# A change to a kernel

A Trainium2 kernel in raw Bass. Each change is traced through the code before it is run; then its result is given, and at the end why.

## The inputs

From the reference program:

~~~python
kernel_name = 'mk_xattn_ffn_d2_seqx_r4_53aaa3'
~~~

The reference program's inputs, by name, type and shape:

~~~text
x: float32 [4, 512, 256]
ctx_1024: float32 [4, 64, 256]
mask_1x1xSxS2_ik1: int32 [1, 1, 512, 64]
L0_xattn_tab_g: float32 [256]
L0_xattn_tab_b: float32 [256]
L0_xattn_vid_g: float32 [256]
L0_xattn_vid_b: float32 [256]
L0_xattn_Wq: float32 [256, 768]
L0_xattn_Wk: float32 [256, 768]
L0_xattn_Wv: float32 [256, 768]
L0_xattn_q_g: float32 [768]
L0_xattn_q_b: float32 [768]
L0_xattn_k_g: float32 [768]
L0_xattn_k_b: float32 [768]
L0_xattn_Wo: float32 [768, 256]
L0_xattn_bo: float32 [256]
L0_ffn_w1_w: float32 [1024, 256]
L0_ffn_w1_s: float32 [1024]
L0_ffn_w2_w: float32 [1024, 256]
L0_ffn_w2_s: float32 [1024]
L0_ffn_h1_w: float32 [1024, 1024]
L0_ffn_h1_s: float32 [1024]
L0_ffn_h2_w: float32 [1024, 1024]
L0_ffn_h2_s: float32 [1024]
L0_ffn_w3_w: float32 [256, 1024]
L0_ffn_w3_s: float32 [256]
L1_xattn_Wq: float32 [256, 256]
L1_xattn_bq: float32 [256]
L1_xattn_Wk: float32 [256, 256]
L1_xattn_bk: float32 [256]
L1_xattn_Wv: float32 [256, 256]
L1_xattn_bv: float32 [256]
L1_xattn_Wo: float32 [256, 256]
L1_xattn_bo: float32 [256]
L1_ffn_gate_w: float32 [256, 8]
L1_ffn_gate_b: float32 [8]
L1_ffn_w1: float32 [8, 256, 1024]
L1_ffn_b1: float32 [8, 1024]
L1_ffn_w2: float32 [8, 1024, 256]
L1_ffn_b2: float32 [8, 256]
~~~

## The kernel

This version passes the check below. Parts that the changes do not touch are left out, as marked.

~~~python
from contextlib import ExitStack
import numpy as np
import concourse.bass as bass
from concourse import mybir
F32 = mybir.dt.float32
F32R = mybir.dt.float32r
I32 = mybir.dt.int32
U32 = mybir.dt.uint32
ALU = mybir.AluOpType
ACT = mybir.ActivationFunctionType
AX = mybir.AxisListType
P = 128
B, S, D = 4, 512, 256
KEYS = 64
ROWS = B * KEYS
TT = S // P
NT = B * TT
KD = D // P
H0, DH0 = 12, 64
INNER = H0 * DH0
PAIRS = H0 // 2
HALF = INNER // 2
HP = H0 // 2
# ... lines 24 to 27 left out
HID = 1024
KH = HID // P
# ... lines 30 to 34 left out
for _name, _n in (("vid_g", KD), ("vid_b", KD), ("tab_g", KD), ("tab_b", KD), ("q_g", PAIRS), ("q_b", PAIRS),
                  ("k_g", PAIRS), ("k_b", PAIRS), ("bq", KD), ("bk", KD), ("w1_s", KH), ("w2_s", KH),
                  ("h1_s", KH), ("h2_s", KH)):
    COLS[_name] = NCOLS
    NCOLS += _n
ROW_AT, NROWS = {}, 0
for _name, _n in (("bo0", D), ("s3", D), ("bv", D), ("bo1", D), ("gate_b", E)):
    ROW_AT[_name] = NROWS
    NROWS += _n
CONST_AT, NCONST = {}, 0
for _name, _n in (("ident", P), ("before", P), ("ones", P), ("kmask", G1), ("vmask", TT * P), ("down", E),
# ... lines 46 to 53 stand in the diff
def after(eng, sem, turn, per_turn, n):
    eng.wait_ge(sem, turn * per_turn + (n + 1))
class Order:
    def __init__(self, eng, sem, turn=None, per_turn=0):
        self.eng, self.sem, self.turn, self.per_turn, self.n = eng, sem, turn, per_turn, 0
    def mark(self, ins):
        ins.then_inc(self.sem, 1)
        self.n += 1
    def join(self):
        if self.turn is None:
            self.eng.wait_ge(self.sem, self.n)
        else:
            after(self.eng, self.sem, self.turn, self.per_turn, self.n)
    def step(self, ins):
        self.mark(ins)
        self.join()
    def end(self):
        assert self.n == self.per_turn, (self.n, self.per_turn)
def build(nc, x, ctxt, mask, cols_d, rows_d, const_d, wk0_d, wv0_d, wq0_d, wo0_d, wk1_d, wv1_d, wq1_d, wo1_d,
          fw1_d, fw2_d, fh1_d, fh2_d, fw3_d, gate_w_d, ew1_d, eb1_d, ew2_d, eb2_d, sorted_x, sorted_y, ffn_copy, out):
    top = ExitStack()
    with top:
        base = -(-nc.sbuf_base // 128) * 128
        def at(name, shape, kb, dt=F32):
            return nc.alloc_sbuf_tensor_at(name, shape, dt, offset=base + int(kb * 1024))
        def sem(name):
            return top.enter_context(nc.semaphore(name))
        x_res = at("x_res", [P, NT, D], 0)
# ... lines 82 to 86 left out
        rstd = at("rstd", [P, NT], 21.4375)
# ... lines 88 to 94 left out
        head_sum = at("head_sum", [P, TT, H1], 26.5)
        k1T = at("k1T", [P, NG1, ROWS], 27)
        v1 = at("v1", [P, B, D], 29)
# ... lines 98 to 100 left out
        keep = at("keep", [P, TT, KEYS], 205.5)
        fill = at("fill", [P, TT, KEYS], 206.5)
        x_in = at("x_in", [P, TT, D], 199.5)
        fw1 = at("fw1", [P, KD, HID], 37.5)
        fw2 = at("fw2", [P, KD, HID], 45.5)
        fh1 = at("fh1", [P, KH, HID], 53.5)
        fw3 = at("fw3", [P, KH, D], 85.5)
        fh2 = at("fh2", [P, KH, HID], 93.5)
        v0 = at("v0", [P, B, INNER], 93.5)
        k0T = at("k0T", [P, PAIRS, ROWS], 105.5)
        wq0 = at("wq0", [P, KD, INNER], 111.5)
# ... lines 112 to 124 stand in the diff
        wv1 = at("wv1", [P, KD, D], 143.5)
        c_raw = at("c_raw", [P, 2, D], 145.5)
        ctx_norm = at("ctx_norm", [P, 2, D], 147.5)
        kvT = at("kvT", [P, KD, ROWS], 149.5)
        kvT2 = at("kvT2", [P, KD, B, 2, KEYS], 151.5)
        cT = at("cT", [P, KD, ROWS], 155.5)
        cT2 = at("cT2", [P, KD, B, 2, KEYS], 157.5)
        k_norm = at("k_norm", [P, 2, INNER], 161.5)
        mask_i = at("mask_i", [P, TT, KEYS], 167.5, I32)
        zeros = at("zeros", [P, D], 168.5)
        f_ha = [at("f_ha_" + n, [P, KH, S], kb, F32R) for n, kb in (("hi", 125.5), ("lo", 141.5))]
        f_hb = [at("f_hb_" + n, [P, KH, S], kb, F32R) for n, kb in (("hi", 157.5), ("lo", 173.5))]
        f_xT = [at("f_xT_" + n, [P, KD, S], kb, F32R) for n, kb in (("hi", 157.5), ("lo", 161.5))]
        f_raw = at("f_raw", [P, 3, S], 189.5)
        any_bits = at("any_bits", [P, KD * HID + KH * HID // 2 + KH * D // 2], 125.5, I32)
        f_tmp = at("f_tmp", [P, 2, D], 195.5)
        f_new = at("f_new", [P, 2, D], 197.5)
        c_tok = at("c_tok", [P, TT, H1, KEYS], 127.5)
        c_pT = at("c_pT", [P, PAIRS1, S], 143.5)
        c_xT = at("c_xT", [P, KD, S], 159.5)
        c_tmp = at("c_tmp", [P, 2, D], 163.5)
        k1_blocks = at("k1_blocks", [P, NG1, G1, KEYS], 181.5)
# ... lines 147 to 149 left out
        c_new = at("c_new", [P, 2, D], 197.5)
# ... lines 151 to 182 left out
        ps = top.enter_context(nc.psum_tensor("ps", [P, 8, 512], F32))
        def con(name, n):
            return const[:, CONST_AT[name]:CONST_AT[name] + n]
        def col(name, i=0):
            return cols[:, COLS[name] + i:COLS[name] + i + 1]
        def row(name, n=D):
            return rows[:, ROW_AT[name]:ROW_AT[name] + n]
        ident = con("ident", P)
        x_tiles = x.rearrange("b (j p) d -> p (b j) d", p=P)
        out_tiles = out.rearrange("b (j p) d -> p (b j) d", p=P)
        ld_small, ld_kv, ld_x, ld_attn, ld_ffn, ld_h2 = (sem(n) for n in (
            "ld_small", "ld_kv", "ld_x", "ld_attn", "ld_ffn", "ld_h2"))
        zero_filled, ffn_copied = sem("zero_filled"), sem("ffn_copied")
        loop_sems = []
# ... lines 197 to 206 stand in the diff
                                         "y_taken", "var", "norm", "dve"))
        f_bits_sum, f_bits_or, f_checked, f_check_own = (sem("f_" + n) for n in ("bits_sum", "bits_or", "checked",
                                                                                 "check_own"))
        c_tp_full, c_tp_out, c_q_full, c_q_out, c_s_full, c_s_taken, c_pv_full, c_pv_out, c_wo_full, c_wo_taken, \
            c_sub, c_exp, c_prob, c_blocks, c_var, c_norm, c_rows, c_dve = (loop_sem("c_" + n) for n in (
                "tp_full", "tp_out", "q_full", "q_out", "s_full", "s_taken", "pv_full", "pv_out", "wo_full",
                "wo_taken", "sub", "exp", "prob", "blocks", "var", "norm", "rows", "dve"))
        e_tp_full, e_xT, e_up_full, e_pre, e_h, e_ht_full, e_hT, e_down_full, e_y_out, e_y_free = (
            loop_sem("e_" + n) for n in ("tp_full", "xT", "up_full", "pre", "h", "ht_full", "hT", "down_full",
# ... lines 216 to 218 left out
        def moments(order, i, chunks):
            nc.vector.nop(nofuse=True)
            for c, chunk in enumerate(chunks):
                order.mark(nc.vector.bn_stats(stats[:, i, 6 * c:6 * c + 6], chunk))
            order.join()
            nc.vector.nop(nofuse=True)
            order.step(nc.vector.bn_aggr(mean_var[:, i, :], stats[:, i, 0:6 * len(chunks)]))
        def add_eps(i, n=1):
            return nc.vector.tensor_scalar_add(var_eps[:, i:i + n], mean_var[:, i:i + n, 1], EPS)
        def rstd_pow(i, n=1):
            return nc.gpsimd.tensor_tensor(rstd[:, i:i + n], var_eps[:, i:i + n], con("minus_half", n), ALU.pow)
        def center_scale(dst, src, i):
            return nc.vector.tensor_scalar(dst, src, mean_var[:, i, 0:1], rstd[:, i:i + 1], ALU.subtract, ALU.mult)
        p_var, p_rstd, p_cnorm, p_knorm, p_pe, p_act, p_v1, p_dve, p_zero = (sem("p_" + n) for n in (
            "var", "rstd", "cnorm", "knorm", "pe", "act", "v1", "dve", "zero"))
        with nc.Block() as block:
            @block.sync
            def _(sp):
# ... lines 237 to 240 left out
                for dst, src in ((wv0, wv0_d), (wk0, wk0_d), (wk1, wk1_d), (wv1, wv1_d)):
                    sp.dma_start(dst[:], src).then_inc(ld_kv, 16)
                sp.dma_start(mask_i[:], mask.rearrange("a b (j p) k -> p (a b j) k", p=P)).then_inc(ld_kv, 16)
                sp.dma_start(x_res[:], x_tiles).then_inc(ld_x, 16)
                for dst, src in ((wq0, wq0_d), (wo0, wo0_d), (wq1, wq1_d), (wo1, wo1_d), (gate_w, gate_w_d)):
                    sp.dma_start(dst[:], src).then_inc(ld_attn, 16)
                for dst, src in zip(ffn_copy, (fw1_d, fw2_d, fh1_d, fw3_d, fh2_d)):
                    sp.dma_start(dst, src).then_inc(ffn_copied, 16)
                sp.wait_ge(ffn_copied, 16 * 5)
                for dst, src in zip((fw1, fw2, fh1, fw3), ffn_copy):
                    sp.dma_start(dst[:], src).then_inc(ld_ffn, 16)
                sp.wait_ge(p_zero, 3)
                sp.dma_start(sorted_x.rearrange("(t p) d -> p t d", p=P),
                             zeros[:].unsqueeze(1).broadcast_to([P, MT, D])).then_inc(zero_filled, 16)
                sp.wait_ge(zero_filled, 16)
            @block.gpsimd
            def _(pool):
# ... lines 258 to 262 left out
                pool.memset(k0_blocks[:], 0.0).then_inc(p_zero, 1)
                pool.memset(v0_blocks[:], 0.0).then_inc(p_zero, 1)
                pool.wait_ge(ld_small, 64)
                for n, (i, m) in enumerate(((0, 2), (2, 1), (3, 1), (0, NT), (0, NT))):
                    pool.wait_ge(p_var, n + 1)
                    rstd_pow(i, m).then_inc(p_rstd, 1)
            @block.vector
            def _(dve):
# ... lines 271 to 274 left out
                add_eps(0, 2).then_inc(p_var, 1)
# ... lines 276 to 279 left out
                for i in range(2):
                    center_scale(ctx_norm[:, i, :], c_raw[:, i, :], i).then_inc(p_cnorm, 1)
# ... lines 282 to 285 left out
                for r in range(2):
                    dve.wait_ge(p_pe, 9 + r)
                    banks = [ps[:, 2 * r + h, 0:HALF] for h in range(2)]
                    moments(order, 2 + r, banks)
                    add_eps(2 + r).then_inc(p_var, 1)
                    dve.wait_ge(p_rstd, 2 + r)
                    center_scale(k_norm[:, r, :].rearrange("p (h n) -> p h n", h=2),
                                 ps[:, 2 * r:2 * r + 2, 0:HALF], 2 + r).then_inc(p_knorm, 1)
# ... lines 294 to 298 left out
                for n, src in ((0, x_res), (1, xn)):
# ... lines 300 to 305 left out
                    add_eps(0, NT).then_inc(p_var, 1)
# ... lines 307 to 360 left out
            def _(act):
                for n, (bank, one, two) in enumerate(((0, kvT, kvT2), (2, cT, cT2))):
                    for k in range(KD):
                        act.wait_ge(p_pe, 2 * n + k + 1)
                        src = ps[:, bank + k, 0:ROWS]
                        how = dict(scale=col("tab_g", k), bias=col("tab_b", k)) if n == 0 else {}
                        nc.scalar.activation(one[:, k, :], src, ACT.Identity, **how).then_inc(p_act, 1)
                        twice = src.rearrange("p (b s) -> p b s", b=B)
                        for half in range(2):
                            ins = nc.scalar.activation(two[:, k, :, half, :], twice, ACT.Identity, **how)
                        ins.then_inc(p_act, 1)
                for b in range(B):
                    act.wait_ge(p_pe, 5 + b)
                    nc.scalar.activation(v0[:, b, :].rearrange("p (h n) -> p h n", h=2),
                                         ps[:, 4 + 2 * (b % 2):6 + 2 * (b % 2), 0:HALF], ACT.Identity)\
                        .then_inc(p_act, 1)
                for o in range(NG1):
                    act.wait_ge(p_pe, 11 + o)
                    nc.scalar.activation(k1T[:, o, :], ps[:, 4 + 2 * o, 0:ROWS], ACT.Identity, bias=col("bk", o))\
                        .then_inc(p_act, 1)
                for g in range(PAIRS):
# ... lines 382 to 404 stand in the diff
            pool.tensor_copy(mean_all[:, bass.ts(turn, TT)], mean_var[:, 0:TT, 0]).then_inc(norm, 1)
        def normalise(pool, dst, batch, done, done_turn, per_turn, first):
            def wide(ap):
                return ap.unsqueeze(2).broadcast_to([P, TT, D])
            pool.nop(nofuse=True)
            pool.tensor_tensor(dst, x_res[:, bass.ts(batch, TT), :], wide(mean_all[:, bass.ts(batch, TT)]),
                               ALU.subtract).then_inc(done, 1)
# ... lines 412 to 544 stand in the diff
                        order.step(nc.vector.tensor_reduce(top_.rearrange("p (h n) -> p h n", h=2), banks, AX.X,
                                                           ALU.max))
                        for h in range(2):
                            ins = nc.vector.tensor_tensor(
                                a_tok[:, j, h * HALF:(h + 1) * HALF].rearrange("p (n k) -> p n k", k=KEYS),
                                banks[:, h], top_[:, h * HP:(h + 1) * HP].unsqueeze(2).broadcast_to([P, HP, KEYS]),
# ... lines 551 to 573 stand in the diff
            n -= RING
            if n < 0:
                after(pe, f_y_taken, turn, TT, 0)
            elif n < 2 * KH:
                after(pe, *((f_up_taken, turn, KH) if n % 2 else (f_act_out, turn, F_HID)), n // 2 + 1)
            elif n < 4 * KH:
                after(pe, f_act_out, turn, F_HID, KH + n - 2 * KH + 1)
            else:
                after(pe, f_y_taken, turn, TT, n - 4 * KH + 1)
        F_MM = 4 * KH + TT
        with nc.Block() as block:
            @block.sync
            def _(sp):
                sp.dma_start(fh2[:], ffn_copy[4]).then_inc(ld_h2, 16)
# ... lines 588 to 594 stand in the diff
            def _(pe):
                def product(exact, out, w, x, w_at, x_at, signal, swap=False, ready=None):
                    n = w.shape[1]
                    def passes(one_pass):
                        for k in range(n):
                            if ready is not None:
# ... lines 601 to 620 left out
                with pe.Fori(0, B) as i:
                    first = pe.value_load(inexact[0:1, 0:1])
# ... lines 623 to 648 left out
            def _(act):
                with act.Fori(0, B) as i:
                    for k in range(KD):
                        after(act, f_tp_full, i, KD, k + 1)
                        nc.scalar.activation(f_xT[0][:, k, :], ps[:, k, :], ACT.Identity).then_inc(f_x_hi, 1)
                    for m in range(F_HID):
# ... lines 655 to 658 left out
                        nc.scalar.activation(f_raw[:, m % 3, :], ps[:, ring_bank(n), :],
                                             ACT.Silu if m < KH else ACT.Gelu,
                                             scale=col(("w1_s", "h1_s", "h2_s")[m // KH], o)).then_inc(f_act_out, 1)
            @block.vector
            def _(dve):
                order = Order(dve, f_check_own)
                for c, weights in enumerate(((fw1, fw2, fh1, fw3), (fh2,))):
# ... lines 666 to 679 left out
                    order.step(nc.vector.tensor_scalar(any_bits[:, 0:used], any_bits[:, 0:used], 0xFFF, None,
                                                       ALU.bitwise_and))
                    nc.vector.tensor_reduce(weight_bits_f[:, c:c + 1], any_bits[:, 0:used], AX.X, ALU.max)\
# ... lines 683 to 685 left out
                with dve.Fori(0, B) as i:
                    order = Order(dve, f_dve, i, F_HID + 3 * TT)
# ... lines 688 to 691 left out
                    for m in range(F_HID):
                        o = m % KH
                        raw = f_raw[:, m % 3, :]
                        if m < KH:
                            after(dve, f_mm_full, i, F_MM, 2 * o + 2)
                            after(dve, f_act_out, i, F_HID, m + 1)
                            nc.vector.scalar_tensor_tensor(raw, ps[:, ring_bank(2 * o + 1), :], col("w2_s", o), raw,
                                                           ALU.mult, ALU.mult).then_inc(f_up_taken, 1)
                            after(dve, f_up_taken, i, KH, o + 1)
                        else:
                            after(dve, f_act_out, i, F_HID, m + 1)
# ... lines 703 to 710 stand in the diff
            @block.sync
            def _(sp):
                sp.dma_start(ew1[:], ew1_d.rearrange("e p k n -> p e k n")).then_inc(ld_ew, 16)
                sp.dma_start(ew2[:, 0:EARLY], ew2_d[0:EARLY].rearrange("e p k n -> p e k n")).then_inc(ld_ew, 16)
            @block.gpsimd
            def _(pool):
                pool.sem_inc(c_in, 2)
                with pool.Fori(0, B) as i:
                    after(pool, c_pv_full, i, NG1, 0)
                    pool.nop(nofuse=True)
                    for o in range(NG1):
                        pool.tensor_tensor(k1_blocks[:, o],
                                           k1T[:, o, bass.ts(i, KEYS)].unsqueeze(1).broadcast_to([P, G1, KEYS]),
                                           con("kmask", G1).unsqueeze(2).broadcast_to([P, G1, KEYS]), ALU.mult)\
                            .then_inc(c_blocks, 1)
                        pool.tensor_tensor(v1_blocks[:, o * TT:(o + 1) * TT, :],
# ... lines 727 to 733 stand in the diff
            @block.tensor
            def _(pe):
                with pe.Fori(0, B) as i:
                    after(pe, c_in, i, 2, 2)
                    after(pe, c_tp_out, i, C_TP, 0)
                    for k in range(KD):
                        for j in range(TT):
                            ins = nc.tensor.transpose(ps[:, k, j * P:(j + 1) * P], x_in[:, j, k * P:(k + 1) * P],
                                                      ident)
                        ins.then_inc(c_tp_full, 1)
                    after(pe, c_tp_out, i, C_TP, KD)
                    after(pe, c_wo_taken, i, TT, 0)
# ... lines 746 to 775 left out
                    for j in range(TT):
# ... lines 777 to 780 left out
                        ins.then_inc(c_wo_full, 1)
            @block.scalar
            def _(act):
                with act.Fori(0, B) as i:
                    for k in range(KD):
                        after(act, c_tp_full, i, C_TP, k + 1)
                        nc.scalar.activation(c_xT[:, k, :], ps[:, k, :], ACT.Identity).then_inc(c_tp_out, 1)
                    for o in range(NG1):
                        after(act, c_q_full, i, NG1, o + 1)
                        nc.scalar.activation(c_qT[:, o, :], ps[:, 6 + o, :], ACT.Identity, scale=DH1 ** -0.5,
                                             bias=scaled[:, 2 * PAIRS + o:2 * PAIRS + o + 1]).then_inc(c_q_out, 1)
# ... lines 792 to 794 left out
                    for g in range(PAIRS1):
                        after(act, c_tp_full, i, C_TP, KD + g + 1)
                        nc.scalar.activation(c_pT[:, g, :], ps[:, g % 2, :], ACT.Identity).then_inc(c_tp_out, 1)
                    for o in range(NG1):
                        after(act, c_pv_full, i, NG1, o + 1)
                        nc.scalar.activation(c_oT[:, o, :], ps[:, 6 + o, :], ACT.Identity).then_inc(c_pv_out, 1)
            @block.vector
            def _(dve):
                with dve.Fori(0, B) as i:
                    order = Order(dve, c_dve, i, 8 * TT)
                    def subtract_max(j):
                        after(dve, c_s_full, i, TT, j + 1)
                        mask_row = keep[:, j:j + 1, :].broadcast_to([P, G1, KEYS])
                        for o in range(NG1):
                            ins = nc.vector.tensor_tensor(
                                c_tok[:, j, o * G1:(o + 1) * G1, :],
                                ps[:, 2 + 2 * (j % 2) + o, :].rearrange("p (g k) -> p g k", k=KEYS), mask_row,
                                ALU.mult)
# ... lines 813 to 817 left out
                        order.step(nc.vector.tensor_tensor(c_tok[:, j], c_tok[:, j],
                                                           fill[:, j:j + 1, :].broadcast_to([P, H1, KEYS]), ALU.add))
                        top_ = head_max[:, j, :]
                        order.step(nc.vector.tensor_reduce(top_, c_tok[:, j], AX.X, ALU.max))
                        nc.vector.tensor_tensor(c_tok[:, j], c_tok[:, j],
                                                top_.unsqueeze(2).broadcast_to([P, H1, KEYS]), ALU.subtract)\
                            .then_inc(c_sub, 1)
                    def divide(j):
                        after(dve, c_exp, i, TT, j + 1)
                        sums = head_sum[:, j, :]
                        order.step(nc.vector.tensor_reduce(sums, c_tok[:, j], AX.X, ALU.add))
                        order.step(nc.vector.reciprocal(sums, sums))
                        nc.vector.tensor_tensor(c_tok[:, j], c_tok[:, j],
                                                sums.unsqueeze(2).broadcast_to([P, H1, KEYS]), ALU.mult)\
                            .then_inc(c_prob, 1)
                    subtract_max(0)
                    for j in range(TT):
# ... lines 835 to 842 stand in the diff
                             "scattered", "gathered", "combined", "stored"))
        with nc.Block() as block:
            @block.sync
            def _(sp):
                sp.dma_start(ew2[:, EARLY:E], ew2_d[EARLY:E].rearrange("e p k n -> p e k n")).then_inc(ld_ew, 16)
                sp.wait_ge(scattered, 16 * NT)
                sp.wait_ge(expert_ready, 1)
                with sp.Fori(0, MT // TURN) as i:
                    for u in range(TURN):
                        t = i * TURN + u
                        e = sp.value_load(expert[0:1, bass.ts(t, 1)], min_val=0, max_val=E - 1)
                        after(sp, e_y_out, i, TURN, u)
                        for dst, src in ((xs[:, u, :], sorted_x[bass.ts(t, P), :]),
                                         (eb1[:, u, :], eb1_d[bass.ts(e, 1), :].broadcast_to([P, HID])),
                                         (eb2[:, u, :], eb2_d[bass.ts(e, 1), :].broadcast_to([P, D]))):
                            sp.dma_start(dst, src).then_inc(e_loaded[u], 16)
                for b in range(B):
                    sp.wait_ge(combined, TT * (b + 1))
                    sp.dma_start(out_tiles[:, b * TT:(b + 1) * TT, :], x_res[:, b * TT:(b + 1) * TT, :])\
                        .then_inc(stored, 16)
                sp.wait_ge(stored, 16 * B)
            @block.gpsimd
            def _(pool):
# ... lines 866 to 869 left out
                with pool.Fori(0, MT // TURN) as i:
                    for u in range(TURN):
                        after(pool, e_y_out, i, TURN, TURN + u)
                        pool.dma_start(sorted_y[bass.ts(i * TURN + u, P), :], ys[:, u, :]).then_inc(e_stored, 16)
# ... lines 874 to 899 left out
                nc.tensor.matmul(ps[:, 3, 0:P], con("before", P), hot, start=True, stop=True).then_inc(g_mm, 1)
# ... lines 901 to 955 left out
            def _(act):
                for b in range(B):
                    for k in range(KD):
# ... lines 959 to 961 left out
                        nc.scalar.activation(g_xT[:, b % 2, k, :], ps[:, k, :], ACT.Identity).then_inc(g_out, 1)
                act.wait_ge(g_v, 1)
                nc.scalar.activation(g_e[:], g_e[:], ACT.Exp).then_inc(g_act, 1)
                with act.Fori(0, MT // TURN) as i:
                    for u in range(TURN):
                        for h in range(2):
                            after(act, e_pre, i, 2 * TURN, 2 * u + h + 1)
                            half = h_tok[:, u % 2, h * S:(h + 1) * S]
                            nc.scalar.activation(half, half, ACT.Gelu).then_inc(e_h, 1)
            @block.vector
            def _(dve):
# ... lines 973 to 975 left out
                dve.wait_ge(g_mm, B)
# ... lines 977 to 991 left out
                dve.wait_ge(g_mm, B + 2)
# ... lines 993 to 1024 left out
                def biased(i, v):
                    for h in range(2):
                        after(dve, e_up_full, i, 2 * TURN, 2 * v + h + 1)
                        nc.vector.tensor_tensor(h_tok[:, v % 2, h * S:(h + 1) * S], ps[:, 2 + 2 * (v % 2) + h, :],
                                                eb1[:, v % TURN, h * S:(h + 1) * S], ALU.add).then_inc(e_pre, 1)
                def tile(i, u, more=True):
# ... lines 1031 to 1040 left out
                    nc.vector.tensor_tensor(ys[:, u, :], ps[:, 1, 0:D], eb2[:, u, :], ALU.add).then_inc(e_y_out, 1)
# ... lines 1042 to 1049 left out
                for t in range(NT):
                    nc.vector.scalar_tensor_tensor(x_res[:, t, :], y_back[:, t, :], weight[:, t:t + 1], x_res[:, t, :],
                                                   ALU.mult, ALU.add).then_inc(combined, 1)
# ... lines 1053 to 1105 left out
~~~

## The check

Each version is built for the chip and then run in the instruction-level simulator with its race detector on. The run must end, and the outputs must be finite and agree with the reference within bounds. A version can fail by a data race, a semaphore race, a deadlock, NaN or inf, wrong values, a read of memory that it has not written, or a refusal by the build. The simulator fills memory that was never written with NaN and refuses most reads of bytes that still belong to an earlier tile.

## Change 1, to the kernel above

~~~diff
--- before.py
+++ after.py
@@ -46,8 +46,6 @@
                   ("full", NT), ("tile_no", MT), ("minus_half", NT)):
     CONST_AT[_name] = NCONST
     NCONST += _n
-A_TP = KD + 2 * PAIRS
-A_MM = 2 * TT
 C_TP = KD + PAIRS1
 F_HID = 3 * KH
 RING = 6
@@ -112,13 +110,14 @@
         wo0 = at("wo0", [P, PAIRS, D], 117.5)
         k0_blocks = at("k0_blocks", [P, PAIRS, P], 123.5)
         v0_blocks = at("v0_blocks", [P, PAIRS, P], 126.5)
-        a_tok = at("a_tok", [P, TT, INNER], 129.5)
+        a_q = at("a_q", [P, TT, INNER], 129.5)
+        a_tok = at("a_tok", [P, TT, INNER], 141.5)
         a_feat = at("a_feat", [P, PAIRS, S], 153.5)
         a_pT = at("a_pT", [P, PAIRS, S], 165.5)
         a_xT = at("a_xT", [P, KD, S], 177.5)
         a_tmp = at("a_tmp", [P, 2, D], 181.5)
         xn = at("xn", [P, NT, D], 183.5)
-        a_new = at("a_new", [P, 2, D], 149.5)
+        a_new = at("a_new", [P, 2, D], 203.5)
         wk0 = at("wk0", [P, KD, INNER], 129.5)
         wv0 = at("wv0", [P, KD, INNER], 135.5)
         wk1 = at("wk1", [P, KD, D], 141.5)
@@ -197,10 +196,12 @@
         def loop_sem(name):
             loop_sems.append(sem(name))
             return loop_sems[-1]
-        a_tp_full, a_tp_out, a_mm_full, a_mm_taken, a_pv_full, a_pv_out, a_wo_full, a_wo_taken, a_exp, a_prob, \
-            a_blocks, a_var, a_rstd, a_norm, a_dve = (loop_sem("a_" + n) for n in (
-                "tp_full", "tp_out", "mm_full", "mm_taken", "pv_full", "pv_out", "wo_full", "wo_taken", "exp",
-                "prob", "blocks", "var", "rstd", "norm", "dve"))
+        a_x_full, a_x_out, a_q_full, a_q_taken, a_qT_full, a_qT_out, a_s_full, a_s_taken, a_pT_full, a_pT_out, \
+            a_pv_full, a_pv_out, a_wo_full, a_wo_taken, a_exp, a_inv, a_prob, a_keys, a_values, a_q_var, a_q_rstd, \
+            a_var, a_norm, a_q_dve, a_s_dve, a_r_dve = (loop_sem("a_" + n) for n in (
+                "x_full", "x_out", "q_full", "q_taken", "qT_full", "qT_out", "s_full", "s_taken", "pT_full",
+                "pT_out", "pv_full", "pv_out", "wo_full", "wo_taken", "exp", "inv", "prob", "keys", "values",
+                "q_var", "q_rstd", "var", "norm", "q_dve", "s_dve", "r_dve"))
         a_in, f_in, c_in, a_kept, f_kept, c_kept = (loop_sem(n + m) for m in ("_in", "_kept") for n in "afc")
         f_tp_full, f_x_hi, f_x_lo, f_mm_full, f_act_out, f_up_taken, f_split, f_y_taken, f_var, f_norm, f_dve = (
             loop_sem("f_" + n) for n in ("tp_full", "x_hi", "x_lo", "mm_full", "act_out", "up_taken", "split",
@@ -382,23 +383,21 @@
                     act.wait_ge(p_pe, 17 + g)
                     nc.scalar.activation(k0T[:, g, :], ps[:, 4 + 2 * (g % 2), 0:ROWS], ACT.Identity,
                                          scale=col("k_g", g), bias=col("k_b", g)).then_inc(p_act, 1)
-        def add_residual(dve, order, turn, full, taken, var, kept, banks, tmp, new, scale=None, bias=None):
-            for j in range(TT):
-                after(dve, full[0], turn, full[1], full[2] + j + 1)
-                by, op = (bias, ALU.add) if scale is None else (scale, ALU.mult)
-                nc.vector.tensor_tensor(tmp[:, j % 2, :], ps[:, banks[j], 0:D], by, op).then_inc(taken[0], 1)
-                after(dve, taken[0], turn, taken[1], taken[2] + j + 1)
-                after(dve, kept, turn, TT, max(j - 1, 0))
-                order.step(nc.vector.tensor_tensor(
-                    new[:, j % 2, :], x_res[:, bass.ts(turn * TT + j, 1), :].rearrange("p a d -> p (a d)"),
-                    tmp[:, j % 2, :], ALU.add))
-                moments(order, j, [new[:, j % 2, :]])
-                add_eps(j).then_inc(var, 1)
-        def keep_rows(pool, turn, var, per_turn, first, kept, new, norm):
-            for j in range(TT):
-                after(pool, var, turn, per_turn, first + j + 1)
-                pool.tensor_copy(x_res[:, bass.ts(turn * TT + j, 1), :], new[:, j % 2:j % 2 + 1, :])\
-                    .then_inc(kept, 1)
+        def residual_tile(dve, order, turn, j, full, taken, var, kept, bank, tmp, new, scale=None, bias=None):
+            after(dve, full[0], turn, full[1], full[2] + j + 1)
+            by, op = (bias, ALU.add) if scale is None else (scale, ALU.mult)
+            nc.vector.tensor_tensor(tmp[:, j % 2, :], ps[:, bank, 0:D], by, op).then_inc(taken, 1)
+            after(dve, taken, turn, TT, j + 1)
+            after(dve, kept, turn, TT, max(j - 1, 0))
+            order.step(nc.vector.tensor_tensor(
+                new[:, j % 2, :], x_res[:, bass.ts(turn * TT + j, 1), :].rearrange("p a d -> p (a d)"),
+                tmp[:, j % 2, :], ALU.add))
+            moments(order, j, [new[:, j % 2, :]])
+            add_eps(j).then_inc(var, 1)
+        def keep_tile(pool, turn, j, var, kept, new):
+            after(pool, var, turn, TT, j + 1)
+            pool.tensor_copy(x_res[:, bass.ts(turn * TT + j, 1), :], new[:, j % 2:j % 2 + 1, :]).then_inc(kept, 1)
+        def keep_moments(pool, turn, norm):
             pool.nop(nofuse=True)
             nc.gpsimd.tensor_tensor(rstd_all[:, bass.ts(turn, TT)], var_eps[:, 0:TT], con("minus_half", TT),
                                     ALU.pow).then_inc(norm, 1)
@@ -412,133 +411,200 @@
             after(pool, done, done_turn, per_turn, first + 1)
             pool.nop(nofuse=True)
             pool.tensor_tensor(dst, dst, wide(rstd_all[:, bass.ts(batch, TT)]), ALU.mult).then_inc(done, 1)
-        A_DVE = TT * 3 + TT * 4 + TT * 3
         with nc.Block() as block:
             @block.gpsimd
             def _(pool):
-                with pool.Fori(0, B) as i:
-                    after(pool, a_tp_full, i, A_TP, 0)
-                    pool.tensor_copy(x_in[:], xn[:, bass.ts(i, TT), :]).then_inc(a_in, 1)
-                    after(pool, a_pv_full, i, PAIRS, 0)
-                    after(pool, a_in, i, 1, 1)
+                def rows_in(b, n):
+                    after(pool, a_x_full, n, KD, 0)
+                    after(pool, a_in, n, 1, 0)
+                    pool.tensor_copy(x_in[:], xn[:, bass.ts(b, TT), :]).then_inc(a_in, 1)
+                def keys(b):
+                    after(pool, a_s_full, b, TT, 0)
                     for h in range(2):
                         half = slice(h * DH0, (h + 1) * DH0)
-                        if h:
-                            after(pool, a_blocks, i, 4, 2)
-                        pool.tensor_copy(k0_blocks[half, :, half], k0T[half, :, bass.ts(i, KEYS)])\
-                            .then_inc(a_blocks, 1)
-                        after(pool, a_blocks, i, 4, 2 * h + 1)
+                        after(pool, a_keys, b, 2, h)
+                        pool.tensor_copy(k0_blocks[half, :, half], k0T[half, :, bass.ts(b, KEYS)])\
+                            .then_inc(a_keys, 1)
+                    after(pool, a_keys, b, 2, 2)
+                def values(b):
+                    after(pool, a_pv_full, b, PAIRS, 0)
+                    for h in range(2):
+                        half = slice(h * DH0, (h + 1) * DH0)
+                        after(pool, a_values, b, 2, h)
                         pool.tensor_copy(v0_blocks[half, :, half],
-                                         v0[half, bass.ts(i, 1), :].rearrange("p a (g c) -> p (a g) c", g=PAIRS)[
-                                             :, :, half]).then_inc(a_blocks, 1)
-                    after(pool, a_blocks, i, 4, 4)
-                    for j in range(TT):
-                        after(pool, a_var, i, 2 * TT, j + 1)
-                        rstd_pow(TT + j).then_inc(a_rstd, 1)
-                    keep_rows(pool, i, a_var, 2 * TT, TT, a_kept, a_new, a_norm)
+                                         v0[half, bass.ts(b, 1), :].rearrange("p a (g c) -> p (a g) c", g=PAIRS)[
+                                             :, :, half]).then_inc(a_values, 1)
+                    after(pool, a_values, b, 2, 2)
+                def q_rstd(b):
+                    for j in range(TT):
+                        after(pool, a_q_var, b, TT, j + 1)
+                        rstd_pow(TT + j).then_inc(a_q_rstd, 1)
+                def divide(b, j):
+                    after(pool, a_inv, b, TT, j + 1)
+                    heads = a_tok[:, j, :].rearrange("p (n k) -> p n k", k=KEYS)
+                    nc.gpsimd.tensor_tensor(
+                        heads, heads, head_sum[:, j, 0:H0].unsqueeze(2).broadcast_to([P, H0, KEYS]), ALU.mult)\
+                        .then_inc(a_prob, 1)
+                def turn(b, first=False, last=False):
+                    values(b)
+                    for j in range(TT):
+                        divide(b, j)
+                        if j and not first:
+                            keep_tile(pool, b - 1, j - 1, a_var, a_kept, a_new)
+                    if not first:
+                        keep_tile(pool, b - 1, TT - 1, a_var, a_kept, a_new)
+                        keep_moments(pool, b - 1, a_norm)
+                    if not last:
+                        q_rstd(b + 1)
+                        keys(b + 1)
+                        rows_in((b + 2) % B, b + 2)
+                rows_in(0, 0)
+                keys(0)
+                q_rstd(0)
+                rows_in(1, 1)
+                turn(0, first=True)
+                with pool.Fori(1, B - 1) as i:
+                    turn(i)
+                turn(B - 1, last=True)
+                for j in range(TT):
+                    keep_tile(pool, B - 1, j, a_var, a_kept, a_new)
+                keep_moments(pool, B - 1, a_norm)
                 pool.wait_ge(a_norm, 2 * B + 1)
+                pool.wait_ge(a_in, B + 2)
                 normalise(pool, x_in[:], 0, f_in, 0, 2, 0)
             @block.tensor
             def _(pe):
-                pe.wait_ge(ld_attn, 80)
-                with pe.Fori(0, B) as i:
-                    after(pe, a_in, i, 1, 1)
-                    after(pe, a_tp_out, i, A_TP, 0)
+                def project(b):
+                    after(pe, a_in, b, 1, 1)
+                    after(pe, a_qT_out, b, PAIRS, 0)
                     for k in range(KD):
                         for j in range(TT):
                             ins = nc.tensor.transpose(ps[:, k, j * P:(j + 1) * P], x_in[:, j, k * P:(k + 1) * P],
                                                       ident)
-                        ins.then_inc(a_tp_full, 1)
-                    after(pe, a_tp_out, i, A_TP, KD)
-                    after(pe, a_mm_taken, i, A_MM, 0)
-                    for j in range(TT):
-                        if j >= 2:
-                            after(pe, a_mm_taken, i, A_MM, j - 1)
+                        ins.then_inc(a_x_full, 1)
+                    after(pe, a_x_out, b, KD, KD)
+                    for j in range(TT):
+                        after(pe, *((a_s_taken, b, TT, j - 1) if j < 2 else (a_q_taken, b, TT, j - 1)))
                         for h in range(2):
                             for k in range(KD):
                                 ins = nc.tensor.matmul(ps[:, 2 + 2 * (j % 2) + h, 0:HALF],
                                                        a_xT[:, k, j * P:(j + 1) * P],
                                                        wq0[:, k, h * HALF:(h + 1) * HALF],
                                                        start=(k == 0), stop=(k == KD - 1))
-                        ins.then_inc(a_mm_full, 1)
-                    after(pe, a_mm_taken, i, A_MM, TT)
+                        ins.then_inc(a_q_full, 1)
+                def transposed(b, src, full, out):
                     for g in range(PAIRS):
-                        after(pe, a_tp_out, i, A_TP, KD + g - 1)
+                        if g >= 2:
+                            after(pe, out, b, PAIRS, g - 1)
                         for j in range(TT):
-                            ins = nc.tensor.transpose(ps[:, g % 2, j * P:(j + 1) * P],
-                                                      a_tok[:, j, g * P:(g + 1) * P], ident)
-                        ins.then_inc(a_tp_full, 1)
-                    after(pe, a_tp_out, i, A_TP, KD + PAIRS)
-                    after(pe, a_blocks, i, 4, 4)
-                    for j in range(TT):
-                        after(pe, a_mm_taken, i, A_MM, TT + j - 1)
+                            ins = nc.tensor.transpose(ps[:, g % 2, j * P:(j + 1) * P], src[:, j, g * P:(g + 1) * P],
+                                                      ident)
+                        ins.then_inc(full, 1)
+                def queries(b):
+                    after(pe, a_q_taken, b, TT, TT)
+                    transposed(b, a_q, a_qT_full, a_qT_out)
+                def scores(b):
+                    after(pe, a_qT_out, b, PAIRS, PAIRS)
+                    after(pe, a_keys, b, 2, 2)
+                    for j in range(TT):
+                        if j >= 2:
+                            after(pe, a_s_taken, b, TT, j - 1)
                         for g in range(PAIRS):
                             ins = nc.tensor.matmul(
                                 ps[:, 2 + 2 * (j % 2) + g // 3, (g % 3) * P:(g % 3 + 1) * P],
                                 a_feat[:, g, j * P:(j + 1) * P], k0_blocks[:, g, :], start=True, stop=True)
-                        ins.then_inc(a_mm_full, 1)
-                    after(pe, a_prob, i, TT, TT)
+                        ins.then_inc(a_s_full, 1)
+                def heads(b):
+                    after(pe, a_prob, b, TT, TT)
+                    transposed(b, a_tok, a_pT_full, a_pT_out)
+                    after(pe, a_wo_taken, b, TT, 0)
+                    after(pe, a_values, b, 2, 2)
                     for g in range(PAIRS):
-                        after(pe, a_tp_out, i, A_TP, KD + PAIRS + g - 1)
-                        for j in range(TT):
-                            ins = nc.tensor.transpose(ps[:, g % 2, j * P:(j + 1) * P],
-                                                      a_tok[:, j, g * P:(g + 1) * P], ident)
-                        ins.then_inc(a_tp_full, 1)
-                    after(pe, a_wo_taken, i, TT, 0)
-                    for g in range(PAIRS):
-                        after(pe, a_tp_out, i, A_TP, KD + PAIRS + g + 1)
-                        after(pe, a_pv_out, i, PAIRS, max(g - 1, 0))
+                        after(pe, a_pT_out, b, PAIRS, g + 1)
+                        if g >= 2:
+                            after(pe, a_pv_out, b, PAIRS, g - 1)
                         nc.tensor.matmul(ps[:, 6 + g % 2, :], v0_blocks[:, g, :], a_pT[:, g, :],
                                          start=True, stop=True).then_inc(a_pv_full, 1)
-                    after(pe, a_pv_out, i, PAIRS, PAIRS)
-                    for j in range(TT):
-                        after(pe, a_wo_taken, i, TT, max(j - 1, 0))
+                def output(b):
+                    after(pe, a_pv_out, b, PAIRS, PAIRS)
+                    for j in range(TT):
+                        if j >= 2:
+                            after(pe, a_wo_taken, b, TT, j - 1)
                         for g in range(PAIRS):
-                            ins = nc.tensor.matmul(ps[:, 7 - j % 2, 0:D], a_feat[:, g, j * P:(j + 1) * P],
+                            ins = nc.tensor.matmul(ps[:, 7 - j % 2, 0:D], a_pT[:, g, j * P:(j + 1) * P],
                                                    wo0[:, g, :], start=(g == 0), stop=(g == PAIRS - 1))
                         ins.then_inc(a_wo_full, 1)
+                def turn(b, first=False, last=False):
+                    scores(b)
+                    if not first:
+                        output(b - 1)
+                    if not last:
+                        project(b + 1)
+                    heads(b)
+                    if not last:
+                        queries(b + 1)
+                pe.wait_ge(ld_attn, 80)
+                project(0)
+                queries(0)
+                turn(0, first=True)
+                with pe.Fori(1, B - 1) as i:
+                    turn(i)
+                turn(B - 1, last=True)
+                output(B - 1)
             @block.scalar
             def _(act):
-                with act.Fori(0, B) as i:
-                    for k in range(KD):
-                        after(act, a_tp_full, i, A_TP, k + 1)
+                def project(b):
+                    for k in range(KD):
+                        after(act, a_x_full, b, KD, k + 1)
                         nc.scalar.activation(a_xT[:, k, :], ps[:, k, :], ACT.Identity, scale=col("vid_g", k),
-                                             bias=col("vid_b", k)).then_inc(a_tp_out, 1)
+                                             bias=col("vid_b", k)).then_inc(a_x_out, 1)
+                def queries(b):
                     for g in range(PAIRS):
-                        after(act, a_tp_full, i, A_TP, KD + g + 1)
+                        after(act, a_qT_full, b, PAIRS, g + 1)
                         nc.scalar.activation(a_feat[:, g, :], ps[:, g % 2, :], ACT.Identity,
                                              scale=scaled[:, g:g + 1], bias=scaled[:, PAIRS + g:PAIRS + g + 1])\
-                            .then_inc(a_tp_out, 1)
-                    for j in range(TT):
-                        after(act, a_mm_taken, i, A_MM, TT + j + 1)
+                            .then_inc(a_qT_out, 1)
+                def turn(b, last=False):
+                    for j in range(TT):
+                        after(act, a_s_taken, b, TT, j + 1)
                         nc.scalar.activation(a_tok[:, j, :], a_tok[:, j, :], ACT.Exp).then_inc(a_exp, 1)
+                    if not last:
+                        project(b + 1)
                     for g in range(PAIRS):
-                        after(act, a_tp_full, i, A_TP, KD + PAIRS + g + 1)
-                        nc.scalar.activation(a_pT[:, g, :], ps[:, g % 2, :], ACT.Identity).then_inc(a_tp_out, 1)
+                        after(act, a_pT_full, b, PAIRS, g + 1)
+                        nc.scalar.activation(a_pT[:, g, :], ps[:, g % 2, :], ACT.Identity).then_inc(a_pT_out, 1)
                     for g in range(PAIRS):
-                        after(act, a_pv_full, i, PAIRS, g + 1)
-                        nc.scalar.activation(a_feat[:, g, :], ps[:, 6 + g % 2, :], ACT.Identity)\
+                        after(act, a_pv_full, b, PAIRS, g + 1)
+                        nc.scalar.activation(a_pT[:, g, :], ps[:, 6 + g % 2, :], ACT.Identity)\
                             .then_inc(a_pv_out, 1)
+                    if not last:
+                        queries(b + 1)
+                project(0)
+                queries(0)
+                with act.Fori(0, B - 1) as i:
+                    turn(i)
+                turn(B - 1, last=True)
             @block.vector
             def _(dve):
-                with dve.Fori(0, B) as i:
-                    order = Order(dve, a_dve, i, A_DVE)
+                def queries(b):
+                    order = Order(dve, a_q_dve, b, 3 * TT)
                     def q_moments(j):
-                        after(dve, a_mm_full, i, A_MM, j + 1)
+                        after(dve, a_q_full, b, TT, j + 1)
                         moments(order, TT + j, [ps[:, 2 + 2 * (j % 2) + h, 0:HALF] for h in range(2)])
-                        add_eps(TT + j).then_inc(a_var, 1)
-                    def q_norm(j):
-                        after(dve, a_rstd, i, TT, j + 1)
-                        center_scale(a_tok[:, j, :].rearrange("p (h n) -> p h n", h=2),
-                                     ps[:, 2 + 2 * (j % 2):4 + 2 * (j % 2), 0:HALF], TT + j)\
-                            .then_inc(a_mm_taken, 1)
+                        add_eps(TT + j).then_inc(a_q_var, 1)
                     q_moments(0)
                     for j in range(TT):
                         if j + 1 < TT:
                             q_moments(j + 1)
-                        q_norm(j)
+                        after(dve, a_q_rstd, b, TT, j + 1)
+                        center_scale(a_q[:, j, :].rearrange("p (h n) -> p h n", h=2),
+                                     ps[:, 2 + 2 * (j % 2):4 + 2 * (j % 2), 0:HALF], TT + j)\
+                            .then_inc(a_q_taken, 1)
+                    order.end()
+                def turn(b, first=False, last=False):
+                    order = Order(dve, a_s_dve, b, 3 * TT)
                     def subtract_max(j):
-                        after(dve, a_mm_full, i, A_MM, TT + j + 1)
+                        after(dve, a_s_full, b, TT, j + 1)
                         top_ = head_max[:, j, 0:H0]
                         banks = ps[:, 2 + 2 * (j % 2):4 + 2 * (j % 2), 0:HALF].rearrange(
                             "p h (n k) -> p h n k", k=KEYS)
@@ -551,23 +617,39 @@
                                 ALU.subtract)
                             if h == 0:
                                 order.mark(ins)
-                        ins.then_inc(a_mm_taken, 1)
-                    def divide(j):
-                        after(dve, a_exp, i, TT, j + 1)
+                        ins.then_inc(a_s_taken, 1)
+                    def invert_sum(j):
+                        after(dve, a_exp, b, TT, j + 1)
                         sums = head_sum[:, j, 0:H0]
-                        heads = a_tok[:, j, :].rearrange("p (n k) -> p n k", k=KEYS)
-                        order.step(nc.vector.tensor_reduce(sums, heads, AX.X, ALU.add))
-                        order.step(nc.vector.reciprocal(sums, sums))
-                        nc.vector.tensor_tensor(heads, heads, sums.unsqueeze(2).broadcast_to([P, H0, KEYS]), ALU.mult)\
-                            .then_inc(a_prob, 1)
+                        order.step(nc.vector.tensor_reduce(
+                            sums, a_tok[:, j, :].rearrange("p (n k) -> p n k", k=KEYS), AX.X, ALU.add))
+                        nc.vector.reciprocal(sums, sums).then_inc(a_inv, 1)
+                    rest = None if first else Order(dve, a_r_dve, b - 1, 3 * TT)
                     subtract_max(0)
                     for j in range(TT):
                         if j + 1 < TT:
                             subtract_max(j + 1)
-                        divide(j)
-                    add_residual(dve, order, i, (a_wo_full, TT, 0), (a_wo_taken, TT, 0), a_var, a_kept,
-                                 [7, 6, 7, 6], a_tmp, a_new, bias=row("bo0"))
+                        invert_sum(j)
+                        if j and not first:
+                            residual(rest, b - 1, j - 1)
+                    if not first:
+                        residual(rest, b - 1, TT - 1)
+                        rest.end()
                     order.end()
+                    if not last:
+                        queries(b + 1)
+                def residual(order, b, j):
+                    residual_tile(dve, order, b, j, (a_wo_full, TT, 0), a_wo_taken, a_var, a_kept, 7 - j % 2,
+                                  a_tmp, a_new, bias=row("bo0"))
+                queries(0)
+                turn(0, first=True)
+                with dve.Fori(1, B - 1) as i:
+                    turn(i)
+                turn(B - 1, last=True)
+                order = Order(dve, a_r_dve, B - 1, 3 * TT)
+                for j in range(TT):
+                    residual(order, B - 1, j)
+                order.end()
         def ring_bank(n):
             return 2 + n % RING
         def ring_free(pe, turn, n):
@@ -588,7 +670,9 @@
             @block.gpsimd
             def _(pool):
                 with pool.Fori(0, B) as i:
-                    keep_rows(pool, i, f_var, TT, 0, f_kept, f_new, f_norm)
+                    for j in range(TT):
+                        keep_tile(pool, i, j, f_var, f_kept, f_new)
+                    keep_moments(pool, i, f_norm)
                     after(pool, f_norm, i, 2, 2)
                     normalise(pool, x_in[:], (i + 1) % B, f_in, i + 1, 2, 0)
             @block.tensor
@@ -703,8 +787,9 @@
                         hi, lo = (part[:, o, :] for part in (f_hb if m // KH == 1 else f_ha))
                         order.step(nc.vector.tensor_copy(hi, raw))
                         nc.vector.tensor_tensor(lo, raw, hi.bitcast(F32), ALU.subtract).then_inc(f_split, 1)
-                    add_residual(dve, order, i, (f_mm_full, F_MM, 4 * KH), (f_y_taken, TT, 0), f_var, f_kept,
-                                 [ring_bank(4 * KH + j) for j in range(TT)], f_tmp, f_new, scale=row("s3"))
+                    for j in range(TT):
+                        residual_tile(dve, order, i, j, (f_mm_full, F_MM, 4 * KH), f_y_taken, f_var, f_kept,
+                                      ring_bank(4 * KH + j), f_tmp, f_new, scale=row("s3"))
                     order.end()
         EARLY = 3
         with nc.Block() as block:
@@ -727,7 +812,9 @@
                                            v1[:, bass.ts(i, 1), o * P:(o + 1) * P].broadcast_to([P, TT, P]),
                                            con("vmask", TT * P).rearrange("p (a c) -> p a c", c=P), ALU.mult)\
                             .then_inc(c_blocks, 1)
-                    keep_rows(pool, i, c_var, TT, 0, c_kept, c_new, c_norm)
+                    for j in range(TT):
+                        keep_tile(pool, i, j, c_var, c_kept, c_new)
+                    keep_moments(pool, i, c_norm)
                     after(pool, c_norm, i, 2, 2)
                     normalise(pool, x_in[:], (i + 1) % B, c_in, i + 1, 2, 0)
                     normalise(pool, xn_e[:, bass.ts(i, TT), :], i, c_rows, i, 2, 0)
@@ -835,8 +922,9 @@
                         if j + 1 < TT:
                             subtract_max(j + 1)
                         divide(j)
-                    add_residual(dve, order, i, (c_wo_full, TT, 0), (c_wo_taken, TT, 0), c_var, c_kept,
-                                 [7, 6, 7, 6], c_tmp, c_new, bias=row("bo1"))
+                    for j in range(TT):
+                        residual_tile(dve, order, i, j, (c_wo_full, TT, 0), c_wo_taken, c_var, c_kept, 7 - j % 2,
+                                      c_tmp, c_new, bias=row("bo1"))
                     order.end()
         g_tp, g_out, g_mm, g_v, g_act, g_dve, g_dve_own, slots_ready, expert_ready, scattered, gathered, combined, stored = (
             sem(n) for n in ("g_tp", "g_out", "g_mm", "g_v", "g_act", "g_dve", "g_dve_own", "slots_ready", "expert_ready",
~~~

### Trace

1. Hunks in order.
 - Constants: `A_TP` and `A_MM` go.
 - Buffers: new `a_q` at 129.5; `a_tok` moves to 141.5, `a_new` to 203.5.
 - Semaphores: the 15 of the first layer become 26.
 - Helpers: `add_residual` becomes `residual_tile`; `keep_rows` becomes `keep_tile` plus `keep_moments`.
 - First block: every engine is software-pipelined over batches. Pool takes the softmax multiply, `a_pT` holds the head outputs, banks 0-7 are reused, and turns 0 and 3 are peeled.
 - f and c blocks: they call the new helpers tile by tile.

2. Space. `a_q` is 4*768*4 = 12288 bytes, 129.5 to 141.5. `a_tok` runs to 153.5, where `a_feat` begins. `a_new` is 2 KiB, 203.5 to 205.5, between `x_in` (199.5 to 203.5) and `keep` (205.5). The preamble's `wk0`, `wv0`, `wk1`, `k_norm` share bytes with these but belong to an earlier Block. No overlap appears among live printed buffers.

3. Counting base. `after` waits for `turn * per_turn + (n + 1)`, so a loop semaphore must start at 1; `pool.wait_ge(a_norm, 2 * B + 1)` agrees. `rows_in` runs with n = 0, 1, 2, 3, 4, five increments, so `a_in` ends at 6 = `B + 2`. In `project(0)`, j = 0 gives a wait for 0, which is legal and already met.

4. Order totals. `queries`: two `bn_stats` marks plus one `bn_aggr` step, 3 per tile, 12 in all. `turn`: reduce step, h = 0 mark, sum step, again 12, since the reciprocal now signals `a_inv`. Residual: add, `bn_stats`, `bn_aggr`, also 12. Each equals `3 * TT`.

5. Banks 0 and 1. Do `project(b + 1)` transposes overwrite unread data? `after(pe, a_qT_out, b, PAIRS, 0)` covers the previous query transposes, and `heads(b)` follows `after(pe, a_x_out, b, KD, KD)`. `queries(b + 1)` follows all six `a_pT_out` waits of `heads(b)`.

6. Banks 2 to 5. `project(b)`, j = 0 waits `a_s_taken` count 4b-1, which is score tile 2 of batch b-1, the last user of banks 2 and 3; j = 1 waits 4b. Scores follow `queries(b)`, which waits for all four `a_q_taken`. Banks 6 and 7: `heads(b)` waits `a_wo_taken` count 4b, and `output(b)` waits all six `a_pv_out`. Same-bank users are separated.

7. SBUF reuse. Does ACT overwrite `a_pT[:, g]` while PE reads it? It waits `a_pv_full` g+1, the matmul that reads that pair. In the next turn `a_pT_full(b+1)` comes after `output(b)` on PE, and the Trainium skill's TensorE page has matmuls completing in program order. The same argument covers `a_feat` (scores before `queries`), `a_q`, `a_xT` and `a_tok`. `head_sum`: DVE rewrites it only after `a_exp(b+1)`, behind `a_s_full(b+1)`, behind `heads(b)`, which waited for all `a_prob(b)`.

8. Deadlock, middle turn b = 1. DVE does score tiles 0, 1, 2 and sums 0, 1, then wants `a_wo_full` of batch 0. PE `scores(1)` needs `a_s_taken` 2 for tile 3, already given, so `output(0)` runs. Output tile 2 needs one `a_wo_taken`, given by residual (0, 0). Residual (0, 2) needs one `a_kept` of batch 0: Pool reaches `keep_tile(0, 0)` after `divide(1, 1)`, whose `a_inv` was signalled. Then `q_rstd(2)` follows `keep_moments(0)`; `project(2)` drains through ACT after its four Exps. `rows_in(3, 3)` wants `a_x_full` 6, met by `project(2)`. In turn 3, Pool interleaves `divide(3, j)` and `keep_tile(2, j - 1)` likewise. The engines progress.

9. Moments storage, slots 0 to 3. `keep_moments` has Pool read `var_eps[:, 0:TT]` and `mean_var[:, 0:TT, 0]` after `keep_tile` 3. The next batch's `residual_tile` rewrites those slots on DVE. What orders that write after the Pool reads? Its only Pool wait is `after(dve, kept, turn, TT, max(j - 1, 0))`; for j = 0 this is met by the last `keep_tile`, which precedes `keep_moments`. `a_kept` alone does not cover the reads.

10. Middle trips. `residual(1, 0)` in DVE turn 2 overwrites what `keep_moments(0)` read. Pool turn 1 issues `keep_moments(0)` and then `q_rstd(2)`, and DVE ended its turn 1 with `queries(2)`, waiting `after(dve, a_q_rstd, b, TT, j + 1)`. That later Pool signal follows the reads in Pool's queue. `residual(2, 0)` in turn 3 has `q_rstd(3)` after `keep_moments(1)` the same way. In the old code the next batch's `a_rstd` did this job.

11. Last trip. Pool in `turn(B - 1, last=True)` runs `values(3)`, divides and keeps of batch 2, then `keep_moments(2)`; `if not last:` drops `q_rstd`. It next waits in `keep_tile(3, 0)` for `a_var`. DVE leaves turn 3 without `queries` and enters the closing loop `residual(order, B - 1, j)`. Tile 0 waits `a_wo_full` 13 counts, its own `a_wo_taken`, and `a_kept` 12 counts, met by `keep_tile(2, 3)`. Then `bn_aggr` writes `mean_var[:, 0, :]` and `add_eps(0)` writes `var_eps[:, 0]`.

12. Could `a_wo_full(3)` carry the order? It depends on `output(3)`, `a_pv_out(3)`, `heads(3)`, `a_values` and `a_prob(3)`; the newest Pool instruction there is `divide(3, 3)`, which precedes `keep_tile(2, 2)` and `keep_moments(2)`. `a_norm` is waited on only by Pool. Tile 1 waits 12 as well; only tile 2, with 13, sees `keep_tile(3, 0)`, after `keep_moments(2)`. So for slots 0 and 1 nothing orders the Pool reads of batch 2's moments before DVE's writes for batch 3. The architecture page of the Trainium skill says engines run in parallel and synchronise only through semaphores.

13. Remaining places. The f and c blocks keep `after(pool, f_norm, i, 2, 2)` and `normalise`, whose signal gates PE's next turn, so DVE's next residual stays behind the moment reads. `bank` 7, 6, 7, 6 equals `7 - j % 2`. Pool's multiply uses SBUF operands only.

14. Weighing. In time the last residual comes well after `keep_moments(2)`, behind the transposes and matmuls of `heads(3)`, so values would probably be right. The order is nevertheless missing on every schedule for `var_eps[:, 0:2]` and `mean_var[:, 0:2]`, and a detector that follows semaphore order would report it. The forecast is a data race in the peeled tail; the doubt is a detector that judges by time.

Verdict before the run: it fails with a data race (chance of passing: 27 in 100).

### Result

The version failed with a data race.

~~~text
RaceCondition: Single-core race (core 0)
WRITE(mean_var_53) without proper synchronization with prior op READ(mean_var_53) which is Pool instruction #84, but this WRITE is only synchronized with Pool instructions through #82.
Prior Instruction I-832 :  PL TensorCopy out=[dt.float32@mean_all_57_set+8:[[16, 128], [1, 4]]] in=[dt.float32@mean_var_53_set:[[32, 128], [2, 4]]]  update:S[a_norm]++1
Current Instruction I-2053 : DVE BNStatsAggregate out=[dt.float32@mean_var_53_set:[[32, 128], [1, 2]]] in=[dt.float32@stats_52_set:[[192, 128], [1, 6]]]  update:S[a_r_dve]++1
~~~

## Trying a fix

Steps 11 and 12 hold. Pool instruction #84, I-832, is the `mean_all` copy of `keep_moments(2)`: offset 8 is `2 * TT`. I-2053 is `bn_aggr` of `residual(order, B - 1, 0)`, ordered only through #82. DVE's closing loop needs batch 2's `a_norm` signals; the middle trips have `a_q_rstd`.

~~~diff
--- before.py
+++ after.py
@@ -648,4 +648,5 @@
                 turn(B - 1, last=True)
                 order = Order(dve, a_r_dve, B - 1, 3 * TT)
+                after(dve, a_norm, B - 1, 2, 0)
                 for j in range(TT):
                     residual(order, B - 1, j)
~~~

`keep_moments` gives two signals a batch, so the wait is for 2 * 3 + 1 = 7: the base 1 and batches 0 to 2, both Pool reads of batch 2 included. The last two signals need DVE's closing `a_var`, so they come after the wait. No deadlock appears, because `keep_moments(2)` needs only residuals issued in turn 3. The f and c blocks keep their own order. The remaining risk is a fault hidden behind this first race. Chance of passing: 88 in 100.

The patched version passed the check.

The patched version passing bears out the missing order; it was not run on a chip. The wait cures the fault. It sits before all of closing tile 0, while the first overwrite is in `bn_aggr`, so it also holds that tile's adds and `bn_stats` behind the Pool reads, which the fault did not require. "needs only residuals issued in turn 3" is false: Pool also passes `divide(3, j)`, which waits for `a_inv`, signalled in turn 3. "Steps 11 and 12 hold" is too broad: step 12's account of which tiles see `keep_tile(3, 0)` is corrected below.

## Why change 1 failed

The rule, from the message, is that a write must be synchronised with an earlier read on another engine. Before the change, `q_norm` waited for `a_rstd` in every trip before `add_residual`, and Pool gave that signal after the previous `keep_rows`. The Trainium skill's architecture page calls unsynchronised access a real hazard on the chip; whether this gap would give wrong values there was not run.

The trace in hindsight. The forecast was right. Steps 11 and 12 decided it.

Step 1 is false in "every engine … turns 0 and 3 are peeled": ScalarE runs `act.Fori(0, B - 1)` and peels only turn 3. Step 2 lists `k_norm` among the sharers, but its bytes (161.5 to 167.5) fall in `a_feat` and `a_pT`, not in `a_q`, `a_tok` or `a_new`. Step 12's "only tile 2, with 13" is false: tile 3 waits for 14 increments, so it is ordered as well; slots 0 and 1 stay uncovered as stated.

Step 13's claim for the f block rests partly on left-out TensorE lines; the c block's `after(pe, c_in, i, 2, 2)` is printed. The result settles step 14's doubt about a detector that judges by time. Step 14's "values would probably be right" is not run.

To carry over. When a loop is software-pipelined and its last turn peeled, list each wait and each signal that `if not last:` drops and check whether it was also the only order between one engine's accesses to a reused slot and another engine's next access to it, where at least one of the two is a write or both are in one PSUM bank and quadrant.
